# A change to a kernel

A Trainium2 kernel in raw Bass. Each change is traced through the code before it is run; then its result is given, and at the end why.

## The inputs

From the reference program:

~~~python
kernel_name = 'mk_adj_ffn_d1_adj_r2_2ec9cd'
~~~

The reference program's inputs, by name, type and shape:

~~~text
x: float32 [4096, 128]
adj: int32 [4096, 4096]
L0_gnn_inlayer2: float32 [4096, 128]
L0_gnn_W: float32 [128, 128]
L0_gnn_b: float32 [128]
L0_gnn_w1: float32 [128]
L0_gnn_b1: float32 [1]
L0_gnn_w2: float32 [128]
L0_gnn_b2: float32 [1]
L0_ffn_gate_w: float32 [128, 8]
L0_ffn_gate_b: float32 [8]
L0_ffn_W1: float32 [8, 128, 256]
L0_ffn_b1: float32 [8, 256]
L0_ffn_W2: float32 [8, 256, 128]
L0_ffn_b2: float32 [8, 128]
~~~

## The kernel

This version passes the check below. Parts that the changes do not touch are left out, as marked.

~~~python
from contextlib import ExitStack
import concourse.bass as bass
from concourse import mybir
P = 128
ALU = mybir.AluOpType
ACT = mybir.ActivationFunctionType
F32 = mybir.dt.float32
F16 = mybir.dt.float16
U8 = mybir.dt.uint8
U32 = mybir.dt.uint32
I32 = mybir.dt.int32
AX_X = mybir.AxisListType.X
RMAX = bass.bass_isa.ReduceOp.max
SLOPE = 0.01
STEEP = 1.0 - SLOPE
LN_EPS = 1e-5
X_SCALE = 1024.0
W_SCALE = 256.0
C_SCALE = 64.0
def gnn_moe_kernel(nc, x, adj, in2, gnn_w, gnn_b, gnn_w1, gnn_b1, gnn_w2, gnn_b2,
                   gate_w, gate_b, W1, b1, W2, b2, shares, out):
    N, D = x.shape
    E, _, H = W1.shape
    NK = N // P
    ST = 512
    NS = N // ST
    TS = ST // P
    Q = 4
    QJ = N // Q
    NB = QJ // P
    PR = 128
    NP = ST // PR
    PS_ = PR // 32
    SLOTS = 8
# ... lines 35 to 37 left out
    FC = H // P
    LAG = 3
    assert D == P and NS % 2 == 0 and E % 4 == 0 and FC == 2 and SLOTS == 2 * NP
    with ExitStack() as ctx:
        def sb(name, shape, dt=F32):
            return ctx.enter_context(nc.sbuf_tensor(name, shape, dt))
        def sem(name):
            return ctx.enter_context(nc.semaphore(name))
        bank = ctx.enter_context(nc.psum_tensor("bank", [P, 8, 512], F32))
        maskT = sb("maskT", [P, 2, ST // 32, NB, 32, 4], U8)
        mask = sb("mask", [P, SLOTS, PS_, QJ], U8)
        g_row = sb("g_row", [P, N])
        Y = sb("Y", [P, NK, D])
        x2 = sb("x2", [P, NK, D])
# ... lines 52 to 55 left out
        w1h = sb("w1h", [P, E, H], F16)
        w1l = sb("w1l", [P, E, H], F16)
        w2h = sb("w2h", [P, E * FC, D], F16)
        w2l = sb("w2l", [P, E * FC, D], F16)
        in2_j = share1[:, :].rearrange("p (k d) -> p k d", d=D)
        xh = share2[:, 0:N // 2].bitcast(F16)
        xl = share2[:, N // 2:N].bitcast(F16)
        x_j = share3[:, :].rearrange("p (k d) -> p k d", d=D)
        w1raw = share3[:, 0:E * H].rearrange("p (e f) -> p e f", e=E)
        w2raw = share3[:, E * H:2 * E * H].rearrange("p (c d) -> p c d", d=D)
        ones = sb("ones", [P, P])
# ... lines 67 to 69 left out
        W_sb = sb("W_sb", [P, D])
        w_col = sb("w_col", [P, 2])
# ... lines 72 to 74 left out
        G12 = sb("G12", [P, 4])
        f1_col = sb("f1_col", [P, NK])
        f2_col = sb("f2_col", [P, NK])
        nf2 = sb("nf2", [P, NK])
# ... lines 79 to 81 left out
        bias_g = sb("bias_g", [P, 1])
        bias_r = sb("bias_r", [P, 1])
        bias_u = sb("bias_u", [P, 1])
        eps = sb("eps", [P, 1])
        nmr = sb("nmr", [P, TS])
        gate_hl = sb("gate_hl", [P, 2 * E], F16)
        lgl = sb("lgl", [P, TS, E])
        r_col = sb("r_col", [P, NK])
        u_col = sb("u_col", [P, NK])
        ru = sb("ru", [P, NK])
        nmru = sb("nmru", [P, NK])
        st1 = sb("st1", [P, NK, 6])
        mv1 = sb("mv1", [P, NK, 2])
        sd1 = sb("sd1", [P, NK])
        rs1 = sb("rs1", [P, NK])
        all_rows = sb("all_rows", [P, D + 1])
        oT = sb("oT", [P, ST])
        empty = sb("empty", [P, ST], F16)
        all_h = sb("all_h", [P, D + 1], F16)
        all_l = sb("all_l", [P, D + 1], F16)
        rinv = sb("rinv", [P, TS])
        st2 = sb("st2", [P, TS, 6])
        mv2 = sb("mv2", [P, TS, 2])
        sd2 = sb("sd2", [P, TS])
        warm = sb("warm", [P, 1])
        rs2 = sb("rs2", [P, TS])
        xn2 = sb("xn2", [P, TS, D])
        xs = sb("xs", [P, TS, D])
        xown = sb("xown", [P, TS, D])
        gate_sb = sb("gate_sb", [P, E])
# ... lines 112 to 115 left out
        b2_sb = sb("b2_sb", [4 * E, D])
        b2h = sb("b2h", [4 * E, D], F16)
        b2l = sb("b2l", [4 * E, D], F16)
        b2hl = sb("b2hl", [4 * E, D], F16)
        upper = sb("upper", [4 * E, 1])
        lower = sb("lower", [4 * E, 1])
        hid = mask[:].rearrange("p a b c -> p (a b c)").bitcast(F32)
        h = hid[:, 0:2 * FC * ST].rearrange("p (r f t) -> p r f t", r=2, f=FC)
        hw = hid[:, 2 * FC * ST:4 * FC * ST].rearrange("p (r f t) -> p r f t", r=2, f=FC)
        cwR = hid[:, 4 * FC * ST:4 * FC * ST + 3 * P].rearrange("p (b t) -> p b t", b=3)
        at32 = maskT[:].rearrange("p a b c d e -> p (a b c d e)").bitcast(F32)
        HR = 8
        hh = at32[:, 0:HR * FC * ST // 2].bitcast(F16).rearrange("p (r f t) -> p r f t", r=HR, f=FC)
        hl = at32[:, HR * FC * ST // 2:HR * FC * ST].bitcast(F16).rearrange("p (r f t) -> p r f t", r=HR, f=FC)
# ... lines 130 to 134 left out
        sel2 = gr[:, 1024:1280].rearrange("p (n e) -> p n e", e=E)
        rowv = gr[:, 1280:1280 + 4 * NK].rearrange("p (v n) -> p v n", v=4)
        cwT = gr[0:4 * E, 1920:1920 + N // 2].bitcast(F16)
        wb = share3[:, :].rearrange("p (e t) -> p e t", e=E)
        cw16 = gr[:, 1408:1408 + 2 * NK * E].bitcast(F16).rearrange("p (n r v e) -> p n r v e", r=2, v=2, e=E)
# ... lines 140 to 151 stand in the diff
        pool_step = sem("pool_step")
        dve_const = sem("dve_const")
        brep_done = sem("brep_done")
        gc_done = sem("gc_done")
        S_step = sem("S_step")
        b2_split = sem("b2_split")
# ... lines 158 to 164 stand in the diff
        bias_ready = sem("bias_ready")
        f1row_ready = sem("f1row_ready")
        grow_ready = sem("grow_ready")
        ru_exp = sem("ru_exp")
        mv1_ready = sem("mv1_ready")
        sd1_ready = sem("sd1_ready")
        rs1_ready = sem("rs1_ready")
        S_ready = sem("S_ready")
        all_ready = sem("all_ready")
# ... lines 174 to 179 stand in the diff
        turned = sem("turned")
        c_ready = sem("c_ready")
        c_used = sem("c_used")
        oT_copied = sem("oT_copied")
        n_ready = sem("n_ready")
# ... lines 185 to 213 left out
        ffn2_done = sem("ffn2_done")
        y_copied = sem("y_copied")
        yt_ready = sem("yt_ready")
        out_added = sem("out_added")
        out_free = sem("out_free")
# ... lines 219 to 231 stand in the diff
        BA = (3, 6, 0)
        GROUPS = ((0, 16), (16, NK - 2 * TS), (NK - 2 * TS, NK))
# ... lines 234 to 255 stand in the diff
            sp.dma_start(w2raw, W2.rearrange("e (c f) d -> f (e c) d", c=FC)).then_inc(w_in, 16)
            def share_out(g):
                n0, n1 = GROUPS[g]
                sp.wait_ge(cwr_copied, g + 1)
                sp.dma_start(shares.rearrange("e (n p) -> n e p", p=P)[n0:n1],
                             cwR[0:(n1 - n0) * E, g]).then_inc(shares_out, 16)
            def share_in(st, half):
                es = slice(half * E // 2, (half + 1) * E // 2)
                src = shares[es, bass.ds(st * ST, ST)].rearrange("(a e) t -> a e t", a=1).to_broadcast([P, E // 2, ST])
                sp.dma_start(wb[:, es], src).then_inc(wb_in[half], 16)
            def store(st):
                sp.wait_ge(out_added, st + 1)
                sp.dma_start(out_v[st], out_sb).then_inc(out_free, 16)
# ... lines 269 to 275 stand in the diff
            share_in(0, 0)
            share_in(0, 1)
            next_shares(1, 0)
            next_shares(1, 1)
# ... lines 280 to 286 left out
            sp.wait_ge(shares_out, 48)
            with sp.Fori(4, NS) as st:
# ... lines 289 to 293 left out
            sp.wait_ge(out_free, 16 * NS + 1)
        @block.gpsimd
        def _(pool):
            pool.memset(lower[:], 1.0).then_inc(pool_step, 1)
            pool.memset(ident[:], 0.0).then_inc(pool_step, 1)
            pool.memset(all_rows[:, D:D + 1], float(N))
# ... lines 300 to 306 left out
            pool.tensor_copy(back[:, 0:D - 1], ident[:, 0:D - 1])
            pool.tensor_scalar(back[:, D - 1:D], ident[:, D - 1:D], -1.0, None, ALU.add)
            pool.tensor_copy(back[:, D:D + 1], ident[:, D - 1:D]).then_inc(pool_step, 1)
# ... lines 310 to 313 left out
            pool.wait_ge(pool_step, 5)
            pool.tensor_scalar(upper[:], lower[:], -1.0, 1.0, ALU.mult, ALU.add).then_inc(pool_step, 1)
            def load_adj(s, par):
                need(pool, turned, (s - 1) * NP)
# ... lines 318 to 341 stand in the diff
            pool.tensor_copy(all_h[:], all_rows[:]).then_inc(S_step, 1)
# ... lines 343 to 357 stand in the diff
            pool.wait_ge(xs_ready, NS)
            pool.tensor_copy(x2[:, (NS - 1) * TS:NS * TS, :], xs[:]).then_inc(x2_kept, 1)
        @block.scalar
        def _(act):
            small = [                     (b_col[:], gnn_b.rearrange("(p a) -> p a", a=1)),
                     (gb12[:, 0:1], gnn_b1.rearrange("(p a) -> p a", a=1).partition_broadcast(P)),
                     (gb12[:, 1:2], gnn_b2.rearrange("(p a) -> p a", a=1).partition_broadcast(P)),
                     (gate_sb[:], gate_w), (gateb_sb[:], gate_b.rearrange("(a e) -> a e", a=1).partition_broadcast(P)),
                     (b1_sb[:], b1.rearrange("e (c f) -> (e c) f", c=FC)),
                     *[(b2_sb[E * i:E * i + E], b2) for i in range(4)]]
            for n, (dst, src) in enumerate(small):
# ... lines 369 to 390 stand in the diff
            def post_b(s):
                act.wait_ge(xs_ready, s + 1)
                act.activation(x2[:, bass.ds(s * TS, TS), :], xs[:], ACT.Copy).then_inc(x2_kept, 1)
            def post_std(s):
                act.wait_ge(mv2_ready, s + 1)
                act.activation(sd2[:], mv2[:, :, 1], ACT.Sqrt, bias=eps[:]).then_inc(sd2_ready, 1)
            def post_c(s):
                if not (isinstance(s, int) and s == NS - 1):
                    act.wait_ge(x2_kept, s + 1)
                act.wait_ge(nmr_ready, s + 1)
                for t in range(TS):
                    ins = act.activation(xn2[:, t], xs[:, t], ACT.Identity, bias=nmr[:, t:t + 1], scale=rs2[:, t:t + 1])
                ins.then_inc(xn2_ready, 1)
            def post_d(s):
                act.wait_ge(xt_ready, s + 1)
                act.activation(xh[:, bass.ds(s * ST, ST)], bank[:, 5, :], ACT.Copy, scale=X_SCALE).then_inc(xh_ready, 1)
            def route_exp(n0, n1, r):
                act.wait_ge(lgd_ready, r + 1)
                act.activation(pr[:, n0:n1], lg[:, n0:n1], ACT.Exp).then_inc(pr_ready, 1)
            def route_copy(n0, n1, r):
                for g in (2,) if r else (0, 1):
                    rows = (GROUPS[g][1] - GROUPS[g][0]) * E
                    act.wait_ge(cwr_ready, 3 if r else 2)
                    act.activation(cwR[0:rows, g], bank[0:rows, 4, P * g:P * g + P], ACT.Copy).then_inc(cwr_copied, 1)
                for n in range(n0, n1, 8):
                    m = min(8, n1 - n)
                    src = bank[0:4 * E, 7 if r else BA[n // 8], 0:m * P // 2].bitcast(F16)
                    act.wait_ge(cwt_ready, n // 8 + 1)
                    act.activation(cwT[:, P * n:P * (n + m)], src, ACT.Copy).then_inc(cwt_copied, 1)
            def supertile(s, par, first=False, last=False):
                for p in range(STEPS):
                    if first:
# ... lines 423 to 428 stand in the diff
                        route_exp(*ROUTE[0])
                    if p == 2 and not first:
                        post_b(s - 1)
                    if p == 3 and not first:
                        post_std(s - 1)
                    if p == 4 and not first:
# ... lines 435 to 443 stand in the diff
            route_copy(*ROUTE[0])
            act.activation(warm[:], eps[:], ACT.Gelu)
            post_a(NS - 1, 1)
            def gelu(j, e):
                for f in range(FC):
                    act.wait_ge(h_ready, FC * j + f + 1)
                    if f == 0:
                        need(act, hw_done, j - 1)
                    act.activation(h[:, e % 2, f], bank[:, 2 * ((e + 1) % 2) + f, :], ACT.Gelu,
                                   bias=b1T[:, FC * e + f:FC * e + f + 1],
                                   scale=1.0 / (X_SCALE * W_SCALE)).then_inc(gelu_done, 1)
            def high(j, e):
                act.wait_ge(hw_done, j + 1)
                need(act, ffn2_done, j + 1 - HR)
                act.activation(hh[:, e % HR], hw[:, e % 2], ACT.Copy).then_inc(hh_done, 1)
            def copy_y(st):
                act.wait_ge(ffn2_done, (st + 1) * E)
                act.activation(y_sb, bank[:, 6, :], ACT.Copy, scale=1.0 / (C_SCALE * W_SCALE)).then_inc(y_copied, 1)
            def experts(st):
                for e in range(E):
                    now = (st, e) if isinstance(st, int) else None
# ... lines 465 to 481 left out
            with act.Fori(PEELED, NS) as st:
# ... lines 483 to 486 left out
        def _(dve):
            steps = [0, 0]
            def link(ins):
                steps[0] += 1
                ins.then_inc(dve_step, 1)
                dve.wait_ge(dve_step, steps[0])
            dve.memset(ones[:], 1.0)
            link(dve.memset(eps[:], LN_EPS))
# ... lines 495 to 527 stand in the diff
            dve.wait_ge(amax_ready, 1)
            F1, F2, NF2 = all_max[:, 0:1], all_max[:, 1:2], all_max[:, 2:3]
            tt = lambda o, a, b, op: dve.tensor_tensor(o, a, b, op)
            link(tt(tmp[:, 0:1], c12[:, 0:1], c12[:, 1:2], ALU.add))
            tt(tmp[:, 1:2], tmp[:, 0:1], F2, ALU.add)
            link(tt(tmp[:, 2:3], F2, NF2, ALU.add))
            link(tt(tmp[:, 3:4], tmp[:, 1:2], F1, ALU.add))
            link(tt(tmp[:, 4:5], tmp[:, 3:4], tmp[:, 2:3], ALU.max))
            link(dve.tensor_scalar(tmp[:, 5:6], tmp[:, 4:5], STEEP, None, ALU.mult))
# ... lines 537 to 553 stand in the diff
            dve.scalar_tensor_tensor(nmru[:], mv1[:, :, 0], -1.0, ru[:], ALU.mult, ALU.mult)
            def row_chunk(k):
                dve.tensor_scalar(Y[:, k, 0:D - 1], x_j[:, k, 0:D - 1], mv1[:, k, 0:1], ru[:, k:k + 1],
# ... lines 557 to 563 stand in the diff
                dve.wait_ge(oT_copied, s + 1)
                dve.tensor_scalar(empty[:], oT[:], 0.0, None, ALU.is_equal).then_inc(empty_ready, 1)
            def post_a(s):
                dve.wait_ge(n_ready, s + 1)
                dve.reciprocal(rinv[:].rearrange("p (b t) -> p b t", b=2), sums[:, :, :, D]).then_inc(rinv_ready, 1)
            def post_sum(s):
                dve.wait_ge(rinv_ready, s + 1)
                for t in range(TS):
                    own = x2[:, s * TS + t] if isinstance(s, int) else x2[:, bass.ds(s * TS + t, 1), :].squeeze(1)
                    ins = dve.scalar_tensor_tensor(xs[:, t], sums[:, t // 2, t % 2, 0:D], rinv[:, t:t + 1],
                                                   own, ALU.mult, ALU.add)
                ins.then_inc(xs_ready, 1)
            def post_b(s, n):
                if n == 0:
                    dve.wait_ge(xs_ready, s + 1)
                    for t in range(TS):
                        ins = dve.bn_stats(st2[:, t], xs[:, t])
                    ins.then_inc(post_step, 1)
                if n == 1:
                    for t in range(TS):
                        ins = dve.bn_aggr(mv2[:, t], st2[:, t])
                    ins.then_inc(mv2_ready, 1)
                if n == 2:
                    dve.wait_ge(sd2_ready, s + 1)
                    dve.reciprocal(rs2[:], sd2[:]).then_inc(post_step, 1)
                if n == 3:
                    dve.scalar_tensor_tensor(nmr[:], mv2[:, :, 0], -1.0, rs2[:], ALU.mult, ALU.mult).then_inc(nmr_ready, 1)
            def post_c(s):
                cols = bass.ds(s * ST, ST)
                dve.wait_ge(xh_ready, s + 1)
                dve.scalar_tensor_tensor(xl[:, cols], bank[:, 5, :], X_SCALE, xh[:, cols], ALU.mult,
                                         ALU.subtract).then_inc(xl_ready, 1)
            def post_d(s):
                halves = bank[:, 7, 0:2 * TS * E].rearrange("p (t v e) -> p t v e", v=2, e=E)
                dve.wait_ge(lgp_ready, s + 1)
                dve.scalar_tensor_tensor(lgl[:], halves[:, :, 1], 1.0 / (X_SCALE * W_SCALE),
                                         gateb_sb[:].unsqueeze(1).to_broadcast([P, TS, E]),
                                         ALU.mult, ALU.add).then_inc(post_step, 1)
                dve.wait_ge(post_step, s * POST + POST)
                dve.scalar_tensor_tensor(lg[:, bass.ds(s * TS, TS), :], halves[:, :, 0], 1.0 / (X_SCALE * W_SCALE),
                                         lgl[:], ALU.mult, ALU.add).then_inc(lg_kept, 1)
            def route_a(n0, n1, r):
                dve.wait_ge(lg_kept, NS - 2 * (1 - r))
                L = lg[:, n0:n1, :]
                link(dve.tensor_reduce(rowv[:, 0, n0:n1], L, AX_X, ALU.max))
                tt(L, L, rowv[:, 0, n0:n1].unsqueeze(2).to_broadcast([P, n1 - n0, E]), ALU.subtract).then_inc(lgd_ready, 1)
            def route_b(n0, n1, r):
# ... lines 611 to 613 left out
                def mark(ins):
                    steps[0] += 1
                    ins.then_inc(dve_step, 1)
                    return steps[0]
                dve.wait_ge(pr_ready, r + 1)
                dve.tensor_reduce(row(1), Pr, AX_X, ALU.add)
                done = mark(dve.tensor_reduce(row(2), Pr, AX_X, ALU.max))
                for chosen, t in ((s1, Pr), (s2, L)):
                    yield
                    dve.wait_ge(dve_step, done)
                    done = mark(tt(code_, t, tok(2), ALU.is_equal))
                    yield
                    dve.wait_ge(dve_step, done)
                    done = mark(tt(code_, code_, order[:].unsqueeze(1).to_broadcast([P, n1 - n0, E]), ALU.mult))
                    yield
                    dve.wait_ge(dve_step, done)
                    done = mark(dve.tensor_reduce(row(3), code_, AX_X, ALU.max))
                    yield
                    dve.wait_ge(dve_step, done)
                    done = mark(tt(chosen, code_, tok(3), ALU.is_equal))
                    if chosen is s1:
                        yield
                        dve.wait_ge(dve_step, done)
                        done = mark(dve.scalar_tensor_tensor(L, s1, -2.0, Pr, ALU.mult, ALU.add))
                        yield
                        dve.wait_ge(dve_step, done)
                        done = mark(dve.tensor_reduce(row(2), L, AX_X, ALU.max))
                yield
                dve.wait_ge(dve_step, done)
                dve.reciprocal(row(0), row(1))
                done = mark(tt(s1, s1, s2, ALU.add))
                yield
                dve.wait_ge(dve_step, done)
                done = mark(tt(Pr, Pr, s1, ALU.mult))
                yield
                dve.wait_ge(dve_step, done)
                done = mark(dve.scalar_tensor_tensor(Pr, Pr, C_SCALE, tok(0), ALU.mult, ALU.mult))
                yield
                dve.wait_ge(dve_step, done)
                twice = Pr.unsqueeze(2).to_broadcast([P, n1 - n0, 2, E])
                done = mark(dve.tensor_copy(cw16[:, n0:n1, :, 0], twice))
                yield
                dve.wait_ge(dve_step, done)
                tt(cw16[:, n0:n1, :, 1], twice, cw16[:, n0:n1, :, 0], ALU.subtract).then_inc(cw_ready, 1)
            BN = (12, 13, 17, 18)
            def supertile(s, par, n, first=False, last=False):
                router = route_b(*ROUTE[0])
# ... lines 661 to 668 stand in the diff
                    dve.scalar_tensor_tensor(
                        c[:, k % CR].rearrange("p (s i) -> p s i", i=32),
                        g_row[:, bass.ds(s * ST, ST)].rearrange("p (s i) -> p s i", i=32), r_col[:, k:k + 1],
                        at[:, par, :, k // 4, k % 4, :], ALU.max, ALU.min).then_inc(c_ready, 1)
                    if k % 8 == 7 and not last:
                        turn(n, k // 8, 1 - par)
                    if not first and k == 5:
                        post_0(s - 1)
# ... lines 677 to 684 stand in the diff
                        post_b(s - 1, BN.index(k))
                    if not first and k == 25:
# ... lines 687 to 704 stand in the diff
            def weigh(j, e, st):
                dve.wait_ge(gelu_done, FC * (j + 1))
                if e % (E // 2) == 0:
                    dve.wait_ge(wb_in[e // (E // 2)], 16 * (st + 1))
                need(dve, hl_done, j - 1)
                dve.tensor_tensor(hw[:, e % 2], h[:, e % 2], wb[:, e].unsqueeze(1).to_broadcast([P, FC, ST]),
                                  ALU.mult).then_inc(hw_done, 1)
            def low(j, e):
                dve.wait_ge(hh_done, j + 1)
                need(dve, ffn2_done, j + 1 - HR)
                dve.tensor_tensor(hl[:, e % HR], hw[:, e % 2], hh[:, e % HR], ALU.subtract).then_inc(hl_done, 1)
            def add_out(st):
                dve.wait_ge(yt_ready, st + 1)
                dve.wait_ge(out_free, st * 16 + 1)
                dve.tensor_tensor(out_sb, bank[:, 5, :].rearrange("p (t d) -> p t d", d=D),
                                  x2[:, bass.ds(st * TS, TS), :], ALU.add).then_inc(out_added, 1)
            dve.memset(tmp[:, 7:8], 0.0).then_inc(out_free, 1)
            router = route_b(*ROUTE[1])
            def experts(st):
                for e in range(E):
                    now = (st, e) if isinstance(st, int) else None
# ... lines 726 to 760 left out
            with dve.Fori(PEELED, NS) as st:
                experts(st)
            low(NS * E - 1, E - 1)
            add_out(NS - 1)
        @block.tensor
# ... lines 766 to 808 stand in the diff
                for t in range(TS):
                    mm(sums[:, t // 2, t % 2, 0:D + 1], oT[:, P * t:P * t + P], back[:, 0:D + 1], start=True, stop=False)
                    if t == 0:
                        pe.wait_ge(empty_ready, s + 1)
                    mm(sums[:, t // 2, t % 2, 0:D + 1], empty[:, P * t:P * t + P], all_h[:], start=False, stop=False)
                    ins = mm(sums[:, t // 2, t % 2, 0:D + 1], empty[:, P * t:P * t + P], all_l[:], start=False, stop=True)
                ins.then_inc(n_ready, 1)
            def post_b(s):
                pe.wait_ge(xn2_ready, s + 1)
                for t in range(TS):
# ... lines 819 to 825 stand in the diff
                    dst = bank[:, 7, 2 * E * t:2 * E * t + 2 * E]
                    mm(dst, xh[:, toks], gate_hl[:], start=True, stop=False)
                    ins = mm(dst[:, 0:E], xl[:, toks], gate_hl[:, 0:E], start=False, stop=True)
                ins.then_inc(lgp_ready, 1)
            def route(n0, n1, r):
                pe.wait_ge(cw_ready, r + 1)
                for g in (2,) if r else (0, 1):
                    a, b = GROUPS[g]
                    pe.transpose(bank[0:(b - a) * E, 4, P * g:P * g + P],
                                 pr[:, a:b, :].rearrange("p n e -> p (n e)"), ident[:]).then_inc(cwr_ready, 1)
                for n in range(n0, n1, 8):
                    m = min(8, n1 - n)
                    dst = bank[0:4 * E, 7 if r else BA[n // 8], :].bitcast(F16)
                    for t in range(m):
                        ins = pe.transpose(dst[:, P * t:P * t + P], cw16[:, n + t].rearrange("p r v e -> p (r v e)"),
                                           ident16[:])
                    ins.then_inc(cwt_ready, 1)
            def supertile(s, par, first=False, last=False):
                for k in range(NK):
                    if first:
# ... lines 846 to 851 stand in the diff
                        post_b(s - 1)
                    if not first and k == 24:
# ... lines 854 to 866 stand in the diff
                need(pe, gelu_done, FC * (j - 1))
                for f in range(FC):
                    wh, wl = w1h[:, e, P * f:P * f + P], w1l[:, e, P * f:P * f + P]
                    dst = bank[:, 2 * ((e + 1) % 2) + f, :]
                    mm(dst, wh, xh[:, cols], start=True, stop=False)
                    mm(dst, wh, xl[:, cols], start=False, stop=False)
                    mm(dst, wl, xh[:, cols], start=False, stop=True).then_inc(h_ready, 1)
            def ffn2(j, e, st):
                dst = bank[:, 6, :]
                if e == 0:
                    need(pe, y_copied, st)
                pe.wait_ge(hl_done, j + 1)
                for f in range(FC):
                    wh, wl, r = w2h[:, FC * e + f], w2l[:, FC * e + f], e % HR
                    mm(dst, wh, hh[:, r, f], start=(e == 0 and f == 0), stop=False)
                    mm(dst, wh, hl[:, r, f], start=False, stop=False)
                    ins = mm(dst, wl, hh[:, r, f], start=False, stop=(e == E - 1 and f == FC - 1))
                ins.then_inc(ffn2_done, 1)
                if e == 0:
                    mm(dst, b2hl[:], cwT[:, bass.ds(st * ST, ST)], start=False, stop=False)
            def turn_y(st):
                pe.wait_ge(y_copied, st + 1)
                for t in range(TS):
                    ins = pe.transpose(bank[:, 5, P * t:P * t + P], y_sb[:, P * t:P * t + P], ident[:])
                ins.then_inc(yt_ready, 1)
            def experts(st):
                for e in range(E):
                    now = (st, e) if isinstance(st, int) else None
# ... lines 895 to 935 left out
~~~

## The check

Each version is built for the chip and then run in the instruction-level simulator with its race detector on. The run must end, and the outputs must be finite and agree with the reference within bounds. A version can fail by a data race, a semaphore race, a deadlock, NaN or inf, wrong values, a read of memory that it has not written, or a refusal by the build. The simulator fills memory that was never written with NaN and refuses most reads of bytes that still belong to an earlier tile.

## Change 1, to the kernel above

~~~diff
--- before.py
+++ after.py
@@ -140,12 +140,15 @@
         y_sb = c[:, 0, :]
         out_sb = c[:, 1, :].rearrange("p (t d) -> p t d", d=D)
         in2T = x2[:, :, :].rearrange("p k d -> p (k d)")
+        prod = Y
+        w_rep = c[:, 2, 0:2 * P].rearrange("p (v d) -> p v d", v=2)
         b_rep = c[:, 2, 2 * P:3 * P]
+        G = c[:, 3, 0:2 * D].rearrange("p (v d) -> p v d", v=2)
         small_in = sem("small_in")
         late_in = sem("late_in")
         in2_in = [sem(f"in2_in{i}") for i in range(2)]
         xj_in = [sem(f"xj_in{i}") for i in range(2)]
-        xn_in = [sem(f"xn_in{i}") for i in range(2)]
+        xn_in = sem("xn_in")
         w_in = sem("w_in")
         adj_in = [sem(f"adj_in{i}") for i in range(2)]
         pool_const = sem("pool_const")
@@ -158,7 +161,6 @@
         g_copied = sem("g_copied")
         in2t_ready = sem("in2t_ready")
         in2t_act = sem("in2t_act")
-        in2t_dve = sem("in2t_dve")
         fcol_made = sem("fcol_made")
         pmax_ready = sem("pmax_ready")
         amax_ready = sem("amax_ready")
@@ -174,6 +176,8 @@
         y_rows = sem("y_rows")
         w_step = sem("w_step")
         wsplit = sem("wsplit")
+        gate_split = sem("gate_split")
+        whi_made = sem("whi_made")
         b1_ready = sem("b1_ready")
         b1_copied = sem("b1_copied")
         dve_step = sem("dve_step")
@@ -219,13 +223,13 @@
         def need(eng, s, v):
             if not (isinstance(v, int) and v <= 0):
                 eng.wait_ge(s, v)
-        def by_chunk(t):
-            return t.rearrange("(q b a e) d -> q a b e d", q=Q, b=NB, a=32, e=4)
+        by_k = lambda t: t.rearrange("(p k) d -> p k d", p=P)
         adj_v = adj.rearrange("(t s i) (q j) -> t q i s j", s=ST // 32, i=32, q=Q)
         out_v = out.rearrange("(n t p) d -> n p t d", t=TS, p=P)
-        dst_k = lambda t, q: t[32 * q:32 * q + 32].rearrange("a (b e) d -> a b (e d)", e=4)
         sums = bank[:, 5:8:2, :].rearrange("p b (t c) -> p b t c", c=256)
-        ROWS = (1, 2, 5, 6, 7, 0)
+        ROWS = (1, 2, 5, 6, 7, 4)
+        KP = 20
+        S_PRE = 16
         AHEAD = 8
         TURN = (0, 1, 2, 5)
         ROUTE = ((0, NK - 2 * TS, 0), (NK - 2 * TS, NK, 1))
@@ -234,22 +238,19 @@
         block = ctx.enter_context(nc.Block())
         @block.sync
         def _(sp):
-            half = NB // 2
+            half = NK // 2
             sp.dma_start(W_sb[:], gnn_w).then_inc(small_in, 16)
             for v, src in enumerate((gnn_w1, gnn_w2)):
                 sp.dma_start(w_col[:, v:v + 1], src.rearrange("(p a) -> p a", a=1)).then_inc(small_in, 16)
-            for b in (0, half):
-                for q in range(Q):
-                    sp.dma_start(dst_k(in2_j, q)[:, b:b + half],
-                                 by_chunk(in2)[q].rearrange("a b e d -> a b (e d)")[:, b:b + half]).then_inc(in2_in[b // half], 16)
-            for b in (0, half):
-                for q in range(Q):
-                    sp.dma_start(dst_k(x_j, q)[:, b:b + half],
-                                 by_chunk(x)[q].rearrange("a b e d -> a b (e d)")[:, b:b + half]).then_inc(xj_in[b // half], 16)
-            x_rows = x.rearrange("(n p) d -> p n d", p=P)
+            for n in range(2):
+                part = slice(n * half, (n + 1) * half)
+                sp.dma_start(in2_j[:, part], by_k(in2)[:, part]).then_inc(in2_in[n], 16)
+            for n in range(2):
+                part = slice(n * half, (n + 1) * half)
+                sp.dma_start(x_j[:, part], by_k(x)[:, part]).then_inc(xj_in[n], 16)
             sp.wait_ge(f1row_ready, NB)
-            sp.dma_start(x2[:, 0:TS], x_rows[:, 0:TS]).then_inc(xn_in[0], 16)
-            sp.dma_start(x2[:, TS:NK], x_rows[:, TS:NK]).then_inc(xn_in[1], 16)
+            sp.dma_start(x2[:], x.rearrange("(n p) d -> p n d", p=P)).then_inc(xn_in, 16)
+            sp.wait_ge(c_used, NK)
             sp.wait_ge(y_rows, NK + 1)
             sp.wait_ge(S_ready, 1)
             sp.dma_start(w1raw, W1.rearrange("e d f -> d e f")).then_inc(w_in, 16)
@@ -269,7 +270,7 @@
             def next_shares(st, half):
                 sp.wait_ge(hw_done, (st - 1) * E + (half + 1) * E // 2)
                 share_in(st, half)
-            sp.wait_ge(wsplit, 4)
+            sp.wait_ge(wsplit, 2)
             share_out(0)
             share_out(1)
             sp.wait_ge(shares_out, 32)
@@ -318,24 +319,22 @@
                 for q in range(Q):
                     pool.dma_start(mask[32 * q:32 * q + 32, par * NP:par * NP + NP].rearrange("a p s j -> a (p s) j"),
                                    adj_v[s, q]).then_inc(adj_in[par], 16)
+            load_adj(0, 0)
             for n in range(2):
-                pool.wait_ge(in2_in[n], 64)
-            load_adj(0, 0)
+                pool.wait_ge(xj_in[n], 16)
             load_adj(1, 1)
             pool.wait_ge(pmax_ready, 1)
             pool.partition_all_reduce(all_max[:], part_max[:], P, RMAX).then_inc(amax_ready, 1)
             splits = [0]
-            def split(raw, hi, lo, arrived=None):
-                if arrived is not None:
-                    pool.wait_ge(*arrived)
+            def split(raw, hi, lo, done):
                 n, splits[0] = splits[0], splits[0] + 1
                 pool.tensor_scalar(raw, raw, W_SCALE, None, ALU.mult).then_inc(w_step, 1)
                 pool.wait_ge(w_step, 2 * n + 1)
                 pool.tensor_copy(hi, raw).then_inc(w_step, 1)
                 pool.wait_ge(w_step, 2 * n + 2)
-                pool.tensor_tensor(lo, raw, hi, ALU.subtract).then_inc(wsplit, 1)
+                pool.tensor_tensor(lo, raw, hi, ALU.subtract).then_inc(done, 1)
             pool.wait_ge(late_in, 16 * 9)
-            split(gate_sb[:], gate_hl[:, 0:E], gate_hl[:, E:2 * E])
+            split(gate_sb[:], gate_hl[:, 0:E], gate_hl[:, E:2 * E], gate_split)
             pool.wait_ge(S_step, 1)
             pool.tensor_scalar(all_rows[:], all_rows[:], ident[:, D - 1:D], None, ALU.mult).then_inc(S_step, 1)
             pool.wait_ge(S_step, 2)
@@ -343,15 +342,13 @@
             pool.wait_ge(S_step, 3)
             pool.tensor_tensor(all_l[:], all_rows[:], all_h[:], ALU.subtract).then_inc(all_ready, 1)
             load_adj(2, 0)
-            split(b2_sb[:], b2h[:], b2l[:])
-            pool.wait_ge(wsplit, 2)
+            split(b2_sb[:], b2h[:], b2l[:], S_step)
+            pool.wait_ge(S_step, 4)
             pool.tensor_scalar(b2h[:], b2h[:], upper[:], None, ALU.mult).then_inc(S_step, 1)
             pool.tensor_scalar(b2l[:], b2l[:], lower[:], None, ALU.mult).then_inc(S_step, 1)
-            pool.wait_ge(S_step, 5)
+            pool.wait_ge(S_step, 6)
             pool.tensor_tensor(b2hl[:], b2l[:], b2h[:], ALU.add).then_inc(b2_split, 1)
             load_adj(3, 1)
-            split(w1raw, w1h[:], w1l[:], arrived=(w_in, 32))
-            split(w2raw, w2h[:], w2l[:])
             with pool.Fori(2, NS // 2) as i:
                 load_adj(i * 2, 0)
                 load_adj(i * 2 + 1, 1)
@@ -369,22 +366,22 @@
                 if len(src.shape) == 3:
                     src = src.rearrange("p a e -> p (a e)")
                 act.dma_start(dst, src).then_inc(small_in if n < 1 else late_in, 16)
-            for b in range(1, NB, 2):
+            act.wait_ge(dve_const, 1)
+            for b in range(NB):
                 act.wait_ge(in2t_ready, b + 1)
                 act.activation(in2T[:, ST * b:ST * b + ST], bank[:, TURN[b % 4], :], ACT.Copy).then_inc(in2t_act, 1)
-            act.wait_ge(dve_const, 1)
-            act.wait_ge(bias_ready, 1)
-            act.activation(r_col[:], f2_col[:], ACT.Exp, bias=bias_r[:], scale=-STEEP).then_inc(ru_exp, 1)
-            act.activation(u_col[:], f2_col[:], ACT.Exp, bias=bias_u[:]).then_inc(ru_exp, 1)
-            g_nat = g_row[:, :].rearrange("p (q b a e) -> p b q a e", q=Q, b=NB, a=32, e=4)
-            for b in range(NB):
-                act.wait_ge(f1row_ready, b + 1)
-                act.activation(g_nat[:, b], bank[:, ROWS[b % len(ROWS)], :].rearrange("p (e q a) -> p q a e", e=4, q=Q),
-                               ACT.Exp, bias=bias_g[:], scale=STEEP).then_inc(grow_ready, 1)
             act.wait_ge(b1_ready, 1)
             act.activation(b1T[:], bank[:, 3, 0:E * FC], ACT.Copy).then_inc(b1_copied, 1)
             act.wait_ge(mv1_ready, 1)
             act.activation(sd1[:], mv1[:, :, 1], ACT.Sqrt, bias=eps[:]).then_inc(sd1_ready, 1)
+            act.wait_ge(bias_ready, 1)
+            act.activation(r_col[:], f2_col[:], ACT.Exp, bias=bias_r[:], scale=-STEEP).then_inc(ru_exp, 1)
+            act.activation(u_col[:], f2_col[:], ACT.Exp, bias=bias_u[:]).then_inc(ru_exp, 1)
+            def g_part(b):
+                act.wait_ge(f1row_ready, b + 1)
+                act.activation(g_row[:, ST * b:ST * b + ST], bank[:, ROWS[b % len(ROWS)], :],
+                               ACT.Exp, bias=bias_g[:], scale=STEEP).then_inc(grow_ready, 1)
+            g_part(0)
             def post_a(s, par):
                 act.wait_ge(c_used, s * NK + NK)
                 act.activation(oT[:], bank[:, par, :], ACT.Copy).then_inc(oT_copied, 1)
@@ -423,6 +420,8 @@
                         for k in range(AHEAD + 4 * p, min(AHEAD + 4 * p + 4, NK)):
                             act.activation(Y[:, k, 0:D - 1], x_j[:, k, 0:D - 1], ACT.Identity, bias=nmru[:, k:k + 1],
                                            scale=ru[:, k:k + 1]).then_inc(y_rows, 1)
+                        if p + 1 < NB:
+                            g_part(p + 1)
                     if p == 0 and not first:
                         post_a(s - 1, 1 - par)
                     if last and p == 0:
@@ -435,9 +434,15 @@
                         post_c(s - 1)
                     if p == 5 and not first:
                         post_d(s - 1)
+                    if p == 6 and isinstance(s, int) and s == 1:
+                        act.wait_ge(w_in, 32)
+                        for raw, hi in ((w1raw, w1h[:]), (w2raw, w2h[:])):
+                            act.activation(hi, raw, ACT.Copy, scale=W_SCALE).then_inc(whi_made, 1)
             act.wait_ge(y_rows, AHEAD + 1)
             supertile(0, 0, first=True)
-            with act.Fori(0, NS // 2 - 1) as i:
+            supertile(1, 1)
+            supertile(2, 0)
+            with act.Fori(1, NS // 2 - 1) as i:
                 supertile(i * 2 + 1, 1)
                 supertile(i * 2 + 2, 0)
             supertile(NS - 1, 1, last=True)
@@ -495,33 +500,44 @@
             dve.drain().then_inc(dve_const, 1)
             dve.wait_ge(small_in, 64)
             B1 = NK // 2
+            for v in range(2):
+                dve.tensor_scalar(w_rep[:, v], ones[:], w_col[:, v:v + 1], None, ALU.mult)
             dve.tensor_scalar(b_rep, ones[:], b_col[:], None, ALU.mult).then_inc(brep_done, 1)
             dve.wait_ge(gc_done, 1)
-            dve.tensor_copy(G12[:], bank[:, 4, 0:4]).then_inc(g_copied, 1)
-            for b in range(0, NB, 2):
-                dve.wait_ge(in2t_ready, b + 1)
-                dve.tensor_copy(in2T[:, ST * b:ST * b + ST], bank[:, TURN[b % 4], :]).then_inc(in2t_dve, 1)
+            dve.tensor_copy(G, bank[:, 4, 0:2 * D].rearrange("p (v d) -> p v d", v=2)).then_inc(g_copied, 1)
+            dve.tensor_copy(G12[:], bank[:, 4, 2 * D:2 * D + 4]).then_inc(g_copied, 1)
+            dve.wait_ge(g_copied, 2)
+            dve.wait_ge(in2_in[1], 16)
+            dve.tensor_tensor(prod[:, 0:NK - KP], in2_j[:, KP:NK], G[:, 0:1].to_broadcast([P, NK - KP, D]), ALU.mult)
+            link(dve.tensor_tensor(prod[:, NK - KP:2 * (NK - KP)], in2_j[:, KP:NK],
+                                   G[:, 1:2].to_broadcast([P, NK - KP, D]), ALU.mult))
+            dve.tensor_reduce(f1_col[:, KP:NK], prod[:, 0:NK - KP], AX_X, ALU.add)
+            link(dve.tensor_reduce(f2_col[:, KP:NK], prod[:, NK - KP:2 * (NK - KP)], AX_X, ALU.add))
             dve.wait_ge(late_in, 16 * 9)
-            dve.wait_ge(g_copied, 1)
             dve.tensor_tensor(c12[:], G12[:, 2:4], gb12[:], ALU.add)
             at = maskT[:].rearrange("p r s b i e -> p r s b e i")
             at32v = maskT[:].rearrange("p r s b i e -> p r s (b i e)").bitcast(U32)
-            mask32 = mask[:].rearrange("p r s j -> p r (s j)").bitcast(U32)
+            mask32 = mask[:].rearrange("p r s j -> p r (s j)").bitcast(U32).rearrange("p r (s w b) -> p r s b w", s=PS_, w=32)
             def turn(n, p, par):
                 dve.wait_ge(adj_in[par], 64 * n)
-                dve.transpose(at32v[:, par, PS_ * p:PS_ * p + PS_, :].rearrange("p s w -> p (s w)"),
+                dve.transpose(at32v[:, par, PS_ * p:PS_ * p + PS_, :].rearrange("p s (b w) -> p s b w", b=NB),
                               mask32[:, par * NP + p]).then_inc(turned, 1)
             def stats(k0, k1):
                 for k in range(k0, k1):
                     ins = dve.bn_stats(st1[:, k], x_j[:, k])
                 return ins
-            dve.wait_ge(xj_in[0], 64)
-            stats(0, B1)
+            for n in range(2):
+                dve.wait_ge(xj_in[n], 16)
+                last = stats(n * B1, (n + 1) * B1)
+            link(last)
+            for k in range(NK):
+                ins = dve.bn_aggr(mv1[:, k], st1[:, k])
+            ins.then_inc(mv1_ready, 1)
             dve.wait_ge(fcol_made, 1)
-            f12 = bank[:, 4, 2 * P:2 * P + 2 * NK].rearrange("p (k v) -> p v k", v=2)
-            dve.tensor_copy(f1_col[:], f12[:, 0])
-            dve.tensor_copy(f2_col[:], f12[:, 1])
-            link(dve.tensor_scalar(nf2[:], f12[:, 1], -1.0, None, ALU.mult))
+            f12 = bank[:, 4, 2 * D + 32:2 * D + 32 + 2 * KP].rearrange("p (k v) -> p v k", v=2)
+            dve.tensor_copy(f1_col[:, 0:KP], f12[:, 0])
+            link(dve.tensor_copy(f2_col[:, 0:KP], f12[:, 1]))
+            link(dve.tensor_scalar(nf2[:], f2_col[:], -1.0, None, ALU.mult))
             dve.tensor_reduce(part_max[:, 0:1], f1_col[:], AX_X, ALU.max)
             dve.tensor_reduce(part_max[:, 1:2], f2_col[:], AX_X, ALU.max)
             dve.tensor_reduce(part_max[:, 2:3], nf2[:], AX_X, ALU.max).then_inc(pmax_ready, 1)
@@ -537,17 +553,10 @@
             dve.scalar_tensor_tensor(bias_g[:], tmp[:, 1:2], STEEP, tmp[:, 5:6], ALU.mult, ALU.subtract)
             dve.scalar_tensor_tensor(bias_r[:], F2, STEEP, tmp[:, 5:6], ALU.mult, ALU.subtract)
             dve.tensor_scalar(bias_u[:], F2, -1.0, None, ALU.mult).then_inc(bias_ready, 1)
-            dve.wait_ge(xj_in[1], 64)
-            link(stats(B1, NK))
-            for k in range(NK):
-                ins = dve.bn_aggr(mv1[:, k], st1[:, k])
-            ins.then_inc(mv1_ready, 1)
-            for p in range(2):
-                turn(1, p, 0)
+            dve.wait_ge(sd1_ready, 1)
+            dve.reciprocal(rs1[:], sd1[:]).then_inc(rs1_ready, 1)
             dve.wait_ge(ru_exp, 2)
             dve.tensor_copy(Y[:, :, D - 1], u_col[:]).then_inc(y_rows, 1)
-            dve.wait_ge(sd1_ready, 1)
-            dve.reciprocal(rs1[:], sd1[:]).then_inc(rs1_ready, 1)
             dve.wait_ge(rs1_ready, 1)
             dve.wait_ge(mv1_ready, 1)
             link(dve.tensor_tensor(ru[:], rs1[:], u_col[:], ALU.mult))
@@ -557,7 +566,7 @@
                                   ALU.subtract, ALU.mult).then_inc(y_rows, 1)
             for k in range(AHEAD):
                 row_chunk(k)
-            for p in range(2, NP):
+            for p in range(NP):
                 turn(1, p, 0)
             POST = 3
             def post_0(s):
@@ -661,8 +670,8 @@
                 for k in range(NK):
                     if k == 0:
                         dve.wait_ge(turned, (s + 1) * NP)
-                    if first and k == 0:
-                        dve.wait_ge(grow_ready, NB)
+                    if k == 0:
+                        dve.wait_ge(grow_ready, 1 if first else NB)
                     need(dve, c_used, s * NK + k - CR + 1)
                     if not first and k in (BN[1], BN[3]):
                         dve.wait_ge(post_step, (s - 1) * POST + (1 if k == BN[1] else 2))
@@ -677,8 +686,7 @@
                     if not first and k == 8:
                         post_a(s - 1)
                     if not first and k == 10:
-                        dve.wait_ge(xn_in[0], 16)
-                        dve.wait_ge(xn_in[1], 16)
+                        dve.wait_ge(xn_in, 16)
                         need(dve, x2_kept, s - 1)
                         post_sum(s - 1)
                     if not first and k in BN:
@@ -687,18 +695,28 @@
                         post_c(s - 1)
                     if not first and k == 30:
                         post_d(s - 1)
-                    if first and k == 4:
+                    if first and k == S_PRE + 6:
                         dve.wait_ge(S_ready, 1)
                         link(dve.tensor_reduce(tmp[:, 6:7], bank[:, 3, P:P + D], AX_X, ALU.add))
                         link(dve.tensor_scalar(tmp[:, 6:7], tmp[:, 6:7], 1.0 / D, None, ALU.mult))
                         dve.tensor_scalar(all_rows[:, 0:D], bank[:, 3, P:P + D], tmp[:, 6:7], None,
                                           ALU.subtract).then_inc(S_step, 1)
+                    if isinstance(s, int) and s == 2 and k % 3 == 0 and k < 24:
+                        v, cols = k // 12, slice(k // 3 % 4 * 512, k // 3 % 4 * 512 + 512)
+                        flat = [(w1raw, w1h, w1l), (w2raw, w2h, w2l)][v]
+                        raw, hi, lo = (w.rearrange("p a b -> p (a b)")[:, cols] for w in (flat[0], flat[1][:], flat[2][:]))
+                        dve.wait_ge(whi_made, v + 1)
+                        ins = dve.scalar_tensor_tensor(lo, raw, W_SCALE, hi, ALU.mult, ALU.subtract)
+                        if k % 12 == 9:
+                            ins.then_inc(wsplit, 1)
                     if last and k == 3:
                         route_a(*ROUTE[0])
                     if last and k >= 9:
                         next(router, None)
             supertile(0, 0, 1, first=True)
-            with dve.Fori(0, NS // 2 - 1) as i:
+            supertile(1, 1, 2)
+            supertile(2, 0, 2)
+            with dve.Fori(1, NS // 2 - 1) as i:
                 supertile(i * 2 + 1, 1, i + 2)
                 supertile(i * 2 + 2, 0, i + 2)
             supertile(NS - 1, 1, 0, last=True)
@@ -766,43 +784,49 @@
         def _(pe):
             mm = pe.matmul
             pe.wait_ge(brep_done, 1)
-            mm(bank[:, 4, 0:2], W_sb[:], w_col[:], start=True, stop=True)
-            mm(bank[:, 4, 2:4], b_rep, w_col[:], start=True, stop=True).then_inc(gc_done, 1)
+            for v in range(2):
+                mm(bank[:, 4, D * v:D * v + D], w_rep[:, v], W_sb[:], start=True, stop=True)
+            mm(bank[:, 4, 2 * D:2 * D + 2], W_sb[:], w_col[:], start=True, stop=True)
+            mm(bank[:, 4, 2 * D + 2:2 * D + 4], b_rep, w_col[:], start=True, stop=True).then_inc(gc_done, 1)
             pe.wait_ge(pool_const, 1)
             def turn_in2(b):
-                pe.wait_ge(in2_in[b // (NB // 2)], 64)
-                need(pe, in2t_act if b % 2 else in2t_dve, (b - 2) // 2)
+                pe.wait_ge(in2_in[b // (NB // 2)], 16)
+                need(pe, in2t_act, b - 3)
                 for e in range(4):
                     ins = pe.transpose(bank[:, TURN[b % 4], P * e:P * e + P], in2_j[:, 4 * b + e], ident[:])
                 ins.then_inc(in2t_ready, 1)
             def f_cols(b):
-                pe.wait_ge(in2t_act if b % 2 else in2t_dve, b // 2 + 1)
+                pe.wait_ge(in2t_act, b + 1)
                 for k in range(4 * b, 4 * b + 4):
-                    ins = mm(bank[:, 4, 2 * P + 2 * k:2 * P + 2 * k + 2], in2T[:, P * k:P * k + P], G12[:, 0:2],
+                    ins = mm(bank[:, 4, 2 * D + 32 + 2 * k:2 * D + 34 + 2 * k], in2T[:, P * k:P * k + P], G12[:, 0:2],
                              start=True, stop=True)
                 return ins
+            FB = KP // 4
             for b in range(NB):
                 turn_in2(b)
                 if b == 2:
-                    pe.wait_ge(g_copied, 1)
-                if b >= 2:
-                    f_cols(b - 2)
-            f_cols(NB - 2)
-            f_cols(NB - 1).then_inc(fcol_made, 1)
+                    pe.wait_ge(g_copied, 2)
+                if 2 <= b < FB + 2:
+                    ins = f_cols(b - 2)
+            ins.then_inc(fcol_made, 1)
             pe.wait_ge(late_in, 16 * 9)
             pe.transpose(bank[:, 3, 0:E * FC], b1_sb[:], ident[0:E * FC, 0:E * FC]).then_inc(b1_ready, 1)
-            for b in range(NB):
+            in2T_i = in2T.rearrange("d (k p) -> d p k", p=P)
+            def f1_row(b):
                 need(pe, grow_ready, b - len(ROWS) + 1)
-                mm(bank[:, ROWS[b % len(ROWS)], :], G12[:, 0:1].to_broadcast([P, P]), in2T[:, ST * b:ST * b + ST],
+                mm(bank[:, ROWS[b % len(ROWS)], :], G12[:, 0:1].to_broadcast([P, P]), in2T_i[:, ST // NK * b:ST // NK * b + ST // NK, :],
                    start=True, stop=True).then_inc(f1row_ready, 1)
+            pe.wait_ge(in2t_act, NB)
+            f1_row(0)
+            def row_sum(k):
+                return mm(bank[:, 3, P:P + D], rs1[:, k:k + 1].to_broadcast([P, P]), x_j[:, k],
+                          start=(k == 0), stop=(k == NK - 1))
             pe.wait_ge(rs1_ready, 1)
             pe.wait_ge(b1_copied, 1)
             for n in range(2):
-                pe.wait_ge(xj_in[n], 64)
-            for k in range(NK):
-                ins = mm(bank[:, 3, P:P + D], rs1[:, k:k + 1].to_broadcast([P, P]), x_j[:, k],
-                         start=(k == 0), stop=(k == NK - 1))
-            ins.then_inc(S_ready, 1)
+                pe.wait_ge(xj_in[n], 16)
+            for k in range(S_PRE):
+                row_sum(k)
             def post_a(s):
                 pe.wait_ge(all_ready, 1)
                 pe.wait_ge(oT_copied, s + 1)
@@ -819,7 +843,7 @@
                     ins = pe.transpose(bank[:, 5, P * t:P * t + P], xn2[:, t], ident[:])
                 ins.then_inc(xt_ready, 1)
             def post_c(s):
-                pe.wait_ge(wsplit, 1)
+                pe.wait_ge(gate_split, 1)
                 pe.wait_ge(xl_ready, s + 1)
                 for t in range(TS):
                     toks = bass.ds(s * ST + P * t, P)
@@ -846,6 +870,12 @@
                         pe.wait_ge(y_rows, k + 2)
                     pe.wait_ge(c_ready, s * NK + k + 1)
                     mm(bank[:, par, :], Y[:, k], c[:, k % CR], start=(k == 0), stop=(k == NK - 1)).then_inc(c_used, 1)
+                    if first and k < NK - S_PRE:
+                        ins = row_sum(S_PRE + k)
+                        if S_PRE + k == NK - 1:
+                            ins.then_inc(S_ready, 1)
+                    if first and k % 4 == 3 and k // 4 + 1 < NB:
+                        f1_row(k // 4 + 1)
                     if not first and k == 4:
                         post_a(s - 1)
                     if not first and k == 19:
@@ -854,13 +884,13 @@
                         post_c(s - 1)
                     if last and k == 25:
                         route(*ROUTE[0])
-            pe.wait_ge(grow_ready, NB)
+            pe.wait_ge(fcol_made, 1)
             supertile(0, 0, first=True)
             with pe.Fori(0, NS // 2 - 1) as i:
                 supertile(i * 2 + 1, 1)
                 supertile(i * 2 + 2, 0)
             supertile(NS - 1, 1, last=True)
-            pe.wait_ge(wsplit, 4)
+            pe.wait_ge(wsplit, 2)
             pe.wait_ge(b2_split, 1)
             def ffn1(j, e, st):
                 cols = bass.ds(st * ST, ST)
~~~

### Trace

1. The hunks, in order.
- Views: `prod = Y`, `w_rep` and `G` in `c` slots 2 and 3; `xn_in` becomes one semaphore; `in2t_dve` goes; `gate_split` and `whi_made` come.
- `by_chunk` becomes `by_k`; `ROWS` ends in 4; `KP = 20`, `S_PRE = 16`.
- SP: one DMA per half of in2 and x, one for `x2`, an added `c_used` wait, `wsplit` 2.
- Pool: reordered `load_adj`, `split` takes `done`, the w1/w2 splits leave.
- ACT: all in2T copies, `g_part` spread over supertile 0, weight high halves at s=1, p=6; supertiles 1 and 2 peeled.
- DVE: part of f1/f2 computed here, strided mask transpose, statistics earlier, `S_PRE + 6`, weight low halves at s=2, peeling.
- PE: G rows, fewer `f_cols`, `f1_row` and `row_sum` inside supertile 0, `gate_split`.

2. Sizes. The uses (`k == 30`, eight halves of 512, w2raw ending at 2·E·H inside share3) fit N=4096, NK=32, NS=8, NB=8, D=128, E=8, H=256. `CR` and `STEPS` are in lines left out.

3. Node order. `by_k` puts node 32p+k at partition p, chunk k. With p=32q+a and k=4b+e, the column within quarter q is j = 32a+4b+e, so its 32-bit word is 8a+b, byte e. The new source `"p r (s w b) -> p r s b w"` with w=32 gives b=8 and steps word 8w+b: block (s,b) holds words 8w+b for w=0..31. After the 32×32 transpose, partition a holds word 8a+b at column i. The destination `(b w)` of maskT is (b, i), byte e. The read `at[:, par, :, k // 4, k % 4, :]` therefore gets adjacency for node 32p+k. Each slot is 4·32·8 = 1024 words, as before. Both operands are SBUF with three free dims, four in all. The Trainium skill gives a 4-D operand pattern and 32×32 blocks, so the form is encodable; whether the builder's transpose takes this shape is not shown.

4. The row of g. `in2T` column 128k+p is node 32p+k. `in2T_i` is `d p k`, and chunk b takes p from 16b to 16b+15 with all 32 k: natural nodes 512b to 512b+511. `g_part(b)` writes `g_row[:, ST*b:...]` in that order. It needs all of in2T, which `pe.wait_ge(in2t_act, NB)` gives. The moving operand is 16×32 = 512 columns into one bank, legal in size.

5. G. `w_rep[:, v]` as stationary gives out[m,n] = Σ w[p]·W[p,n], the vector of the old `G12` repeated on each partition. Bank 4 uses columns 0–255, 256–257, 258–259, all single matmuls on disjoint columns, so clearing written-bits loses no sum. `gc_done` follows the last. DVE copies both, then waits `g_copied` 2; PE waits `g_copied` 2 at b=2 before `f_cols(0)` writes columns 288 onward. No bank overlap in time.
Is `prod` within Y? 2·(32−20) = 24 chunks of 32. The products are linked before the reductions, and the second reduction is linked before Y gets `u_col`. The in2 chunks 20–31 lie in half 1, awaited by `in2_in[1]`, 16, one DMA. `c` slot 2 was already used by `b_rep`; slot 3 rests on CR, not printed. Its words 0–255 fit in 512.

6. f columns. `FB` = 5; `f_cols` runs at b=2..6, covering k 0–19, and `ins` keeps the last of `f_cols(4)`. DVE reads 288–327 after `fcol_made`. `nf2` is taken after a link, with the reduced half linked earlier. `turn_in2(b)` reuses a bank of b−4 and waits `in2t_act` b−3: correct.

7. Start-up order. ACT: in2T copies, b1, sd1 (mv1_ready), then r/u exponentials, `g_part(0)`. DVE: statistics to `mv1_ready`, `fcol_made`, maxima, bias, then waits `sd1_ready`. PE: fcol_made, b1 transpose, `f1_row(0)`, then `rs1_ready`. Pool reaches the reduction after in-flight x loads. No cycle. `small_in` gets 3 + 1 DMAs = 64.

8. Does supertile 0 block itself? PE issues `f1_row(b)` after k=4b−1, which needs y_rows 4b+1. DVE supplies 9; ACT step p adds chunks 8+4p to 11+4p before `g_part(p+1)`. For b=1, k=3 needs 5; for b=3, k=11 needs 13, given by step 0; for b=7, k=27 needs 29, given by step 4. DVE k=0 needs only `grow_ready` 1, which covers columns 0–511 for s=0. The seven further parts need step p=6 to exist, so STEPS ≥ 7. STEPS is left out; the `min(AHEAD + 4 * p + 4, NK)` clamp does nothing with six steps, so it suggests more, without settling it.

9. Banks in supertile 0. Accumulator 0, row sum 3, rows 1,2,5,6,7,4,1,2. Row 6 waits grow_ready 1 and row 7 waits 2. Row 5 in bank 4 comes after k=19, whose c_ready follows the DVE read of `f12` in program order. Could supertile 1 overwrite bank 1 while ACT reads row 6? Its first matmul waits c_ready 33, and DVE at s=1, k=0 waits `grow_ready` NB. Closed, and the same wait guards banks 5 and 7 for `post_a`.

10. Row sum. `start=(k == 0)` once in bank 3, after `b1_copied`; no other start touches bank 3 before k=15 ends the sum and raises `S_ready`. DVE waits for it at k=22, having published c past 15. Pool then takes S_step 1, 2, 3, raises `all_ready`, and PE waits for it at s=1, k=4. Pool's earlier waits are on input DMAs only. `load_adj(2, 0)` comes later, but its turn is at s=1, k=7 and waits `adj_in` 128.

11. x2. SP waits `f1row_ready` 8 before loading over in2T; PE's f_cols are earlier on that queue, and matmuls complete in program order by the Trainium skill. DVE waits `xn_in` 16 at s=1, k=10; ACT overwrites after `xs_ready`.

12. Weights. SP loads over x_j after `y_rows` 33 and `S_ready`, so DVE, ACT and PE have finished with it. ACT at s=1, p=6 waits `w_in` 32 (both DMAs), writes the highs and raises `whi_made`. DVE at s=2, k=0,3,6,9 takes four 512-column pieces of w1 after 1; k=12..21 takes w2 after 2. `wsplit` rises at k=9 and 21: 2, which SP and PE await before share3 is reused and before ffn1. ACT's wait for x at step 5 hangs on s=1 work of PE and DVE, done before s=2. The lows equal 256·raw − hi, as before.

13. Pool counts. Gate split uses w_step 1, 2 and `gate_split` 1. The b2 split uses w_step 3, 4 and raises S_step from 3 to 4; the two products make 6, awaited as 6. No other increment can meet these.

14. Peeling. DVE n: s=0 → 1, s=1 and 2 → 2, Fori from i=1 → 3 and on, equal to the old sequence. ACT likewise. `post_sum` accepts an integer s, and `need(dve, x2_kept, 0)` is skipped for s=1. PE stays looped, its counts being affine in s.

15. Weighing. No printed line yields a fault. Remaining doubts are STEPS, CR and the builder's acceptance of the strided transpose and the 3-D moving operand. The riskiest new access is the PE write of supertile 1 into bank 1, lately holding row 6; `dve.wait_ge(grow_ready, 1 if first else NB)` closes it. The forecast is that the version passes.

Verdict before the run: it passes the check (chance of passing: 77 in 100).

### Result

The version passed the check. It also gave the right result on a Trainium2 chip.

## Why change 1 passed

A near version failed with a data race:

~~~text
RaceCondition: Single-core race (core 0)
READ(mask) without proper synchronization with prior op WRITE(mask) that updates adj_in1 to 80, but this READ only waited on adj_in1 >= 64. The prior op is SDMA packets on SWDGE queue 0 (qPoolDynamic) engines 0,1,2,3,4,5,6,7,8,9,10,11,12,13,14,15 (#12 on engine 0).
Prior Instruction I-200 :  PL DMACopy wait:S[turned]>=8 out=[dt.uint8@mask_set+16384:[[32768, 32], [1024, 16], [1, 1024]]] in=[dt.int32@in_adj_set+6291456:[[4096, 32], [131072, 16], [1, 1024]]] queue=qPoolDynamic mode=Copy oob_is_err=True cce_op=AluOpType.bypass single_packet=False ant_dge_precooked=False  update:S[adj_in1]+=16
[cut]
~~~

From that version to this one:

~~~diff
--- before.py
+++ after.py
@@ -703,8 +703,8 @@
                                           ALU.subtract).then_inc(S_step, 1)
                     if isinstance(s, int) and s == 2 and k % 3 == 0 and k < 24:
-                        n, cols = k // 12, slice(k // 3 % 4 * 512, k // 3 % 4 * 512 + 512)
-                        flat = [(w1raw, w1h, w1l), (w2raw, w2h, w2l)][n]
+                        v, cols = k // 12, slice(k // 3 % 4 * 512, k // 3 % 4 * 512 + 512)
+                        flat = [(w1raw, w1h, w1l), (w2raw, w2h, w2l)][v]
                         raw, hi, lo = (w.rearrange("p a b -> p (a b)")[:, cols] for w in (flat[0], flat[1][:], flat[2][:]))
-                        dve.wait_ge(whi_made, n + 1)
+                        dve.wait_ge(whi_made, v + 1)
                         ins = dve.scalar_tensor_tensor(lo, raw, W_SCALE, hi, ALU.mult, ALU.subtract)
                         if k % 12 == 9:
~~~

The easiest place to break is the new weight block inside DVE `supertile(s, par, n, ...)`. That function's `n` also sets the wait in `turn(n, k // 8, 1 - par)`, namely `dve.wait_ge(adj_in[par], 64 * n)`. This version names the weight index `v`, so `n` stays 2 in `supertile(2, 0, 2)`. The turns at k=7, 15, 23 and 31 then wait for `adj_in[1]` 128: four DMAs of 16 from `load_adj(1, 1)` and four from `load_adj(3, 1)`.

The near version bound `n` to `k // 12`. After k=6 it is 0, so the k=7 turn waits for 0; the later three turns have n=1 and wait for 64. The 64 was already covered by the turns of supertile 0.

I-200 fits load 3. Its source offset 6291456 is 3·512·4096, its wait is `turned` 8 = (3−1)·4, and its destination offset 16384 is slot 4 of 4096 bytes. It lifts `adj_in1` from 64 to 80, while the READ had waited only for 64. The printed part of the message does not name the reading instruction; the k=7 turn of supertile 2 is likely.

The deciding rule, from the message, is that a read of `mask` must wait for the count its writing DMAs reach.

The trace in hindsight. The forecast was right. Step 14 came nearest: it recounted `n` as 1, 2, 2 and then 3, but only from the call arguments. Neither it nor step 12 asked whether the new block rebinds `n`, the hazard of the near version; step 15 named bank 1 as the riskiest place instead.

Step 10 is false in "Pool's earlier waits are on input DMAs only": Pool also waits `pool.wait_ge(pmax_ready, 1)`, raised by DVE.

Step 8 rested on `STEPS` and step 5 on `CR`, both left out. The result settles both, and the build's acceptance of the strided transpose and of the 3-D moving operand.

To carry over. When code is inserted into a loop body of a builder function, check that no name it assigns is a parameter or variable that any line of the loop uses in a semaphore count.
